# A change to a kernel

A Trainium2 kernel in raw Bass. Each change is traced through the code before it is run; then its result is given, and at the end why.

## The inputs

The reference program's inputs, by name, type and shape:

~~~text
x: float32 [4, 512, 512]
ctx_2048: float32 [4, 64, 512]
mask_BxSxS2_ff0: float32 [4, 512, 64]
g_xattn: float32 [2]
g_ffn: float32 [2]
L0_xattn_wq: float32 [512, 2048]
L0_xattn_wk: float32 [512, 512]
L0_xattn_wv: float32 [512, 512]
L0_xattn_wo: float32 [2048, 512]
L0_xattn_wk_ctx: float32 [512, 512]
L0_xattn_wv_ctx: float32 [512, 512]
L0_xattn_q_norm_w: float32 [128]
L0_xattn_k_norm_w: float32 [128]
L0_ffn_gate_w: float32 [16, 512]
L0_ffn_w_gate: float32 [16, 512, 352]
L0_ffn_w_up: float32 [16, 512, 352]
L0_ffn_w_down: float32 [16, 352, 512]
L0_ffn_sw_gate: float32 [512, 704]
L0_ffn_sw_up: float32 [512, 704]
L0_ffn_sw_down: float32 [704, 512]
L1_xattn_wq: float32 [512, 512]
L1_xattn_bq: float32 [512]
L1_xattn_wk: float32 [512, 512]
L1_xattn_bk: float32 [512]
L1_xattn_wv: float32 [512, 512]
L1_xattn_bv: float32 [512]
L1_xattn_wo: float32 [512, 512]
L1_xattn_bo: float32 [512]
L1_ffn_w1: float32 [2048, 512]
L1_ffn_g1: float32 [512]
L1_ffn_w2: float32 [2048, 512]
L1_ffn_g2: float32 [512]
L1_ffn_w3: float32 [512, 2048]
L1_ffn_g3: float32 [2048]
~~~

## The kernel

This version passes the check below. Parts that the changes do not touch are left out, as marked.

~~~python
from contextlib import ExitStack
import numpy as np
import concourse.bass as bass
from concourse import mybir
F32 = mybir.dt.float32
F32R = mybir.dt.float32r
BF16 = mybir.dt.bfloat16
F16 = mybir.dt.float16
I32 = mybir.dt.int32
ALU = mybir.AluOpType
ACT = mybir.ActivationFunctionType
AX = mybir.AxisListType
P = 128
B = 4
L = 512
D = 512
KD = D // P
NT = B * L // P
BT = L // P
T = 64
HD = 128
KVH = 4
GH = 4
KEYS = T + L
E = 16
TOPK = 4
I = 352
IS = 704
CAP = 256
# ... lines 30 to 42 left out
        self.eng, self.sem, self.before, self.count = eng, sem, 0, 0
    def base(self, before):
        self.before, self.count = before, 0
# ... lines 46 to 50 left out
class Scope:
    def __init__(self, nc, ctx, stage):
        self.nc, self.ctx, self.stage, self.sems = nc, ctx, stage, []
# ... lines 54 to 57 left out
    def sb(self, name, shape, dt=F32):
        return self.ctx.enter_context(self.nc.sbuf_tensor(f"{self.stage}_{name}", shape, dt))
    def ps(self, name, shape, dt=F32):
        return self.ctx.enter_context(self.nc.psum_tensor(f"{self.stage}_{name}", shape, dt))
    def sem(self, name):
        self.sems.append(self.nc.alloc_semaphore(f"{self.stage}_{name}"))
        return self.sems[-1]
def hold(eng):
    eng.nop(nofuse=True)
def mm3(pe, out, lhs_hi, lhs_lo, rhs_hi, rhs_lo, first, last):
    pe.matmul(out, lhs_hi, rhs_lo, start=first, stop=False)
    pe.matmul(out, lhs_lo, rhs_hi, start=False, stop=False)
    return pe.matmul(out, lhs_hi, rhs_hi, start=False, stop=last)
def attention0_stage(nc, x, ident, tri, gates, xT, xh, xl, next_weights, next_loaded, xn_dram, x_in, ctx_in, wq_in, wk_in, wv_in, wo_in, wkc_in, wvc_in, qw_in, kw_in, g_xattn, g_ffn,
# ... lines 72 to 170 left out
    with ExitStack() as ctx:
        s_ = Scope(nc, ctx, "a0")
        raw = s_.sb("raw", [P, KD, 512])
# ... lines 174 to 199 left out
        ssc, msc, src = (s_.sb(n, [P, 2, KVH]) for n in ("ssc", "msc", "src"))
# ... lines 201 to 219 left out
        S = s_.ps("S", [P, 4, 512])
        TR = s_.ps("TR", [P, 2, 512])
# ... lines 222 to 250 left out
        SPLIT = KEYS // 2
        def pair(t, h):
            at = 0 if keys(t) <= 512 else 512 - SPLIT
            return S[:, 2 * (h % 2):2 * (h % 2) + 2].rearrange("p a n -> p (a n)")[:, at:at + keys(t)]
        def tok(t):
# ... lines 256 to 258 left out
        def rows(kt):
            return T if kt == 0 else P
        with nc.Block() as block:
            @block.sync
            def _(sp):
                def load_pair(g, dst, first_in, second_in, sem):
                    for a, src in enumerate((first_in, second_in)):
                        sp.dma_start(dst[:, :, a], src[:, bass.ds(g * HD, HD)].rearrange("(k p) n -> p k n", p=P)).then_inc(sem, 16)
                def load_q(g):
                    sp.dma_start(raw[:], wq_in[:, bass.ds(g * GH * HD, GH * HD)].rearrange("(k p) n -> p k n", p=P)).then_inc(raw_loaded, 16)
                def load_o(g):
                    sp.dma_start(raw[:], wo_in[bass.ds(g * GH * HD, GH * HD), :].rearrange("(k p) n -> p k n", p=P)).then_inc(raw_loaded, 16)
# ... lines 271 to 292 left out
                sp.dma_start(ident[:], consts["ident"]).then_inc(ident_loaded, 16)
# ... lines 294 to 325 left out
                for s in range(SLOTS):
# ... lines 327 to 346 left out
                    for i in range(3):
# ... lines 348 to 352 left out
                        if (s, i) in TERNS:
                            n = TERNS[s, i]
                            sp.wait_ge(piece_used, PIECES + n + 1)
                            store_tern(n)
# ... lines 357 to 365 stand in the diff
                        sp.wait_ge(total_stored, 16)
                        sp.dma_start(pw[:, 0, 0:3 * P], total_dram.rearrange("p j -> (p j)").partition_broadcast(P)).then_inc(total_loaded, 16)
                        sp.wait_ge(mean_ready, 1)
                        load_piece(PIECES)
# ... lines 370 to 379 left out
            def _(act):
                act.wait_ge(ident_loaded, 16)
                act.activation(ident_b[:], ident[:], ACT.Copy).then_inc(half_ready, 1)
                def do(name, i, s, m):
                    if name == "z":
                        act.wait_ge(ctx_turned, i + 1)
                        act.activation(ctxT[i], TR[:, TR_USE["Z", i, 0][0]].rearrange("p (k t) -> p k t", k=KD),
                                       ACT.Copy).then_inc(ctx_copied, 1)
                    if name == "r" and s < SLOTS and row(s, 5, i) is not None:
                        t = row(s, 5, i)
                        act.wait_ge(xn_turned, t + 1)
                        act.activation(xT[:, :, tok(t)], TR[:, TR_USE["R", t, 0][0]].rearrange("p (k t) -> p k t", k=KD),
                                       ACT.Copy).then_inc(xT_ready, 1)
                    if name == "u" and (s == BEGIN or s % PERIOD == PERIOD - 3):
                        t = 0 if s == BEGIN else s + 3
                        if live(t, 0):
                            act.wait_ge(wkv_loaded, 32 * (t // PERIOD + 1))
                            until(act, kv_full, tile, t - 1, m)
                            act.activation(wkvh[:], wkv.rearrange("p k a n -> p k (a n)"), ACT.Copy).then_inc(kvh_ready, 1)
# ... lines 399 to 403 left out
                    if name == "h":
                        act.wait_ge(ck_turned, i + 1)
                        act.activation(kcT[:, i], TR[:, TR_USE["H", i, 0][0]].rearrange("p (h n) -> p h n", h=KVH), ACT.Copy).then_inc(ck_copied, 1)
                    if name == "d":
                        act.wait_ge(cv_full, i + 1)
                        act.activation(vc[:, i], A[:, A_USE["G", i, 0][0]], ACT.Copy).then_inc(cv_copied, 1)
# ... lines 410 to 412 left out
                    if name == "L" and s == SLOTS:
                        act.wait_ge(xT_ready, PERIOD + BT)
                        for k in (0, 2):
                            act.activation(xh[:, k:k + 2], xT[:, k:k + 2, 0:L], ACT.Copy).then_inc(xh_ready, 1)
                    if name == "w" and (s == BEGIN or s % PERIOD in (1, PERIOD - 2)):
                        part = 1 if s % PERIOD == 1 else 0
                        t = 0 if s == BEGIN else s + (2, -1)[part]
                        if live(t, 0):
                            until(act, raw_loaded, loads(part), t, m)
                            until(act, (q_full, wo_full)[part], (tile, opened)[part], t - 1, m)
                            for k in range(KD):
                                act.activation(whi[:, part, k], raw[:, k], ACT.Copy).then_inc(whi_ready, 1)
# ... lines 425 to 428 left out
                    if name == "x" and live(s, 3):
# ... lines 430 to 433 left out
                        act.activation(xch[:, t % 2], xT[:, :, tok(t)], ACT.Copy).then_inc(xhi_ready, 1)
# ... lines 435 to 446 left out
                    if name == "g" and live(s, -1):
                        t = s - 1
                        until(act, p_turned, turn(i), t, m)
                        act.activation(pT[0:rows(i), i % 2], TR[0:rows(i), TR_USE["P", t, i][0]], ACT.Copy).then_inc(pT_ready, 1)
                    if name == "o" and live(s, -1):
                        t = s - 1
                        until(act, o_full, tile, t, m)
                        act.activation(oth[:], A[:, A_USE["V", t, 0][0]], ACT.Copy).then_inc(o_hi, 1)
                    if name == "k" and live(s, 1):
                        t = s + 1
                        until(act, k_turned, tile, t, m)
                        act.activation(kT[:, par(t), key_cols(t)], TR[:, TR_USE["K", t, 0][0], 0:P], ACT.Copy).then_inc(kT_ready, 1)
                    if name == "t" and live(s, 1):
                        t = s + 1
                        until(act, q_turned, tile, t, m)
                        act.activation(qT[:, t % 2], TR[:, TR_USE["T", t, 0][0]], ACT.Copy).then_inc(qT_ready, 1)
                    if name == "v" and live(s, 2):
# ... lines 464 to 468 left out
                        act.activation(vf[:, par(t), 1 + t % BT], bank[:, HD:2 * HD], ACT.Copy).then_inc(kv_act, 1)
# ... lines 470 to 478 left out
            def _(ve):
                ve.memset(mhalf[:], -0.5).then_inc(tab_ready, 1)
                ve.memset(heps[:], HD * 1e-6).then_inc(tab_ready, 1)
                def do(name, i, s, m):
# ... lines 483 to 494 left out
                    if name == "X" and row(s, 5, i) is not None:
# ... lines 496 to 502 left out
                        ve.tensor_scalar(xn[:, u], x[:, t % PERIOD], mv[:, u, 0:1], rstd[:, u:u + 1], ALU.subtract, ALU.mult).then_inc(xn_ready, 1)
                    if name == "r":
# ... lines 505 to 507 left out
                        ve.tensor_copy(xT[:, :, tok(t)], S[:, i].rearrange("p (k t) -> p k t", k=KD)).then_inc(xT_ready, 1)
                    if name == "L" and s == SLOTS + 1:
                        for n, k in enumerate((0, 2)):
                            ve.wait_ge(xh_ready, n + 1)
                            ve.tensor_tensor(xl[:, k:k + 2], xT[:, k:k + 2, 0:L], xh[:, k:k + 2].bitcast(F32), ALU.subtract).then_inc(xl_ready, 1)
# ... lines 513 to 516 left out
                    if name == "u":
                        ve.wait_ge(kvh_ready, 1)
                        ve.tensor_tensor(wkvl[:], wkv.rearrange("p k a n -> p k (a n)"), wkvh[:].bitcast(F32), ALU.subtract).then_inc(kvl_ready, 1)
# ... lines 520 to 550 left out
                    if name == "j" and (s, i) in TERNS:
# ... lines 552 to 559 left out
                        ve.scalar_tensor_tensor(tern[:, u], pw[:, u], thr[:, j:j + 1], below, ALU.is_gt, ALU.subtract).then_inc(piece_used, 1)
# ... lines 561 to 600 left out
            def _(pool):
                pool.wait_ge(tab_ready, 2)
                def do(name, i, s, m):
# ... lines 604 to 607 left out
                    if name == "w" and (s == BEGIN or s % PERIOD in (1, PERIOD - 2)):
                        part = 1 if s % PERIOD == 1 else 0
                        t = 0 if s == BEGIN else s + (2, -1)[part]
                        if live(t, 0):
                            for k in range(KD):
                                until(pool, whi_ready, chunk(part, k), t, m)
                                pool.tensor_tensor(wlo[:, part, k], raw[:, k], whi[:, part, k].bitcast(F32),
                                                   ALU.subtract).then_inc(wlo_ready, 1)
                    if name == "x" and live(s, 3):
                        t = s + 3
                        until(pool, xhi_ready, tile, t, m)
                        pool.tensor_tensor(xcl[:, t % 2], xT[:, :, tok(t)], xch[:, t % 2].bitcast(F32), ALU.subtract).then_inc(xlo_ready, 1)
# ... lines 620 to 636 left out
                    if name == "u" and s % PERIOD == PERIOD - 3:
                        t = s + 3
                        if live(t, 0):
                            pool.wait_ge(kvh_ready, t // PERIOD + 1)
                            pool.tensor_tensor(wkvl[:], wkv.rearrange("p k a n -> p k (a n)"), wkvh[:].bitcast(F32), ALU.subtract).then_inc(kvl_ready, 1)
                    if name == "c":
# ... lines 643 to 645 left out
                        pool.tensor_tensor(src[:, i], msc[:, i], mhalf[:, 0:KVH], ALU.pow).then_inc(ck_rs, 1)
                        pool.wait_ge(ck_done, i + 1)
                        pool.wait_ge(ck_rs, i + 1)
                        pool.tensor_tensor(kc[:, i], kc[:, i], src[:, i].unsqueeze(2).broadcast_to([P, KVH, HD]), ALU.mult).then_inc(ck_ready, 1)
                walk(pool, POOL_ORDER, do)
            @block.tensor
            def _(pe):
# ... lines 653 to 665 left out
                        sem, count = {"P": (pT_ready, turn(before[2])), "T": (qT_ready, tile), "K": (kT_ready, tile),
                                      "Z": (ctx_copied, tile), "R": (xT_ready, tile), "H": (ck_copied, tile)}[before[0]]
                        until(pe, sem, count, before[1], m)
                    return TR[:, bank]
                def do(name, i, s, m):
# ... lines 671 to 711 left out
                    if name == "S":
# ... lines 713 to 720 left out
                        pieces = [(0, nk)] if nk <= 512 else [(0, SPLIT), (SPLIT, nk)]
# ... lines 722 to 724 left out
                    if name == "W":
# ... lines 726 to 730 left out
                        bank, hq = A[:, A_USE["W", t, 0][0]], slice(i * P, (i + 1) * P)
                        last = mm3(pe, bank, oth[:, hq], otl[:, hq], whi[:, 1, i], wlo[:, 1, i], i == 0, i == GH - 1)
                        if i == GH - 1:
                            last.then_inc(wo_full, 1)
                    if name == "k":
# ... lines 736 to 741 left out
                        for k in (2 * i, 2 * i + 1):
                            last = mm3(pe, bank, xch[:, t % 2, k], xcl[:, t % 2, k], wkvh[:, k], wkvl[:, k], k == 0, k == KD - 1)
                        if i == 1:
                            last.then_inc(kv_full, 1)
                    if name == "q":
# ... lines 747 to 750 left out
                        last = mm3(pe, A[:, A_USE["q", t, 0][0]], xch[:, t % 2, i], xcl[:, t % 2, i], whi[:, 0, i], wlo[:, 0, i],
# ... lines 752 to 754 left out
                    if name == "P":
# ... lines 756 to 761 left out
                        for h in range(GH):
                            last = pe.transpose(bank[:, h * P:(h + 1) * P], pr[t % 2][:, h, c0:c0 + P], ident[:])
                        last.then_inc(p_turned, 1)
                    if name == "V":
# ... lines 766 to 771 left out
                        r, nkt = slice(0, rows(i)), t % BT + 2
# ... lines 773 to 775 left out
                    if name == "K":
                        until(pe, q_ready, tile, t, m)
                        bank = bank_of_TR("K", t, 0, s, m)
                        pe.transpose(bank[:, 0:P], qa[:, t % 2, GH], ident[:]).then_inc(k_turned, 1)
                    if name == "T":
                        until(pe, q_ready, tile, t, m)
                        bank = bank_of_TR("T", t, 0, s, m)
                        for h in range(GH):
                            last = pe.transpose(bank[:, h * P:(h + 1) * P], qa[:, t % 2, h], ident[:])
                        last.then_inc(q_turned, 1)
                walk(pe, PE_ORDER, do)
def ffn0_front_stage(nc, x, ident, tri, gates, xT, xh, xl, w_loaded, gate_in, consts, sd_in, ex_raw, ex_loaded, ex_weights,
                     xn_dram, y_dram, y_stored, ids, slot_weight, xg, gathered):
    IT = [P] * 5 + [IS - 5 * P]
# ... lines 790 to 795 stand in the diff
    ES = E * NS
    PARTS = 5
# ... lines 798 to 805 stand in the diff
        dl = s.sb("dl", [R0, NI, D], F32R)
        midh, midl = (s.sb(q, [P, NI, L], F32R) for q in ("midh", "midl"))
        raw = [xT[:, :, L + z * IS:L + (z + 1) * IS] for z in range(2)]
        sil, mid = (s.sb(q, [P, 2, L]) for q in ("sil", "mid"))
        gw = sil[0:E, 0]
        parts_raw = sil[:, 1, 0:NT * TOPK * PARTS]
# ... lines 812 to 835 left out
        choice = [[xT[:, 2 * u + z, 0:NT * ES * PARTS // 4].bitcast(BF16).rearrange("p (t s v) -> p t s v", t=NT // 2, s=ES)
                   for z in range(2)] for u in range(2)]
        GB = s.ps("GB", [P, 2, 512])
        UB = s.ps("UB", [P, 2, 512])
        DN = s.ps("DN", [P, 2, 512])
        LG = s.ps("LG", [P, 512])
# ... lines 842 to 848 stand in the diff
        x_hi, x_lo, gu_full, silu_done, mid_done, mid_hi, mid_lo, dn_full, x_done = (s.sem(q) for q in (
            "x_hi", "x_lo", "gu_full", "silu_done", "mid_done", "mid_hi", "mid_lo", "dn_full", "x_done"))
        centred, exp_done, mask_ready, rank_ready, rows_ready, found_ready, ids_ready = (s.sem(q) for q in (
            "centred", "exp_done", "mask_ready", "rank_ready", "rows_ready", "found_ready", "ids_ready"))
        flat = lambda t: t[:].rearrange("p t e -> p (t e)")
# ... lines 854 to 860 stand in the diff
                sp.dma_start(gw, gate_in).then_inc(gw_loaded, 16)
                sp.dma_start(numbers[:], consts["numbers"].partition_broadcast(P)).then_inc(r_loaded, 16)
# ... lines 863 to 869 stand in the diff
                def store_norm(i):
                    sp.wait_ge(xn_ready, i - BT + 1)
                    sp.dma_start(xn_dram[i * P:(i + 1) * P, :], ring[:, i % RING]).then_inc(stored[i % RING], 16)
                for i in range(BT, NT):
                    store_norm(i)
                for i in range(NT):
                    if i == NT - BT:
                        sp.wait_ge(gu_full, NI * B)
# ... lines 878 to 895 left out
            def _(pe):
                def turn(i):
                    pe.wait_ge(xn_ready, i - BT + 1)
                    if i >= BT + 2:
                        pe.wait_ge(copied, i - BT - 1)
                    for k in range(KD):
                        last = pe.transpose(DN[:, i % 2, k * P:(k + 1) * P], ring[:, i % RING, k * P:(k + 1) * P], ident[:])
                    last.then_inc(turned, 1)
                def logits(i):
                    if i >= BT:
                        pe.wait_ge(copied, i - BT + 1)
                    for k in range(KD):
# ... lines 908 to 939 stand in the diff
                    for t in range(NT - 1):
                        later = NT - 1 - t
                        last = pe.matmul(R[:, (t + 1) * E:NE].rearrange("p (t e) -> p t e", e=E), ones_b[:],
                                         mask_b[:, t:t + 1].broadcast_to([P, later, E]), start=False, stop=later == 1)
                    last.then_inc(rank_ready, 1)
                def collect(j):
                    pe.wait_ge(rows_ready, j + 1)
                    for t in range(NT):
                        last = pe.matmul(R[:, NE:NE + ES * PARTS], at_slot[:, j % 2, t],
# ... lines 949 to 964 stand in the diff
                                turn(i)
                            for i in late(t - 2) if t > 1 else ():
                                logits(i)
                        if b == 2 and t in (2, 4):
                            collect(t // 2 - 1)
# ... lines 970 to 981 stand in the diff
            def _(act):
                def copy(i):
                    act.wait_ge(turned, i - BT + 1)
                    if i == BT:
                        act.wait_ge(w_lo, 2 * KD)
                    act.activation(xT[:, :, i * P:(i + 1) * P], DN[:, i % 2].rearrange("p (k t) -> p k t", k=KD),
                                   ACT.Copy).then_inc(copied, 1)
# ... lines 989 to 998 stand in the diff
                        if b == 0 and t > 0:
# ... lines 1000 to 1018 stand in the diff
                        act.wait_ge(copied, NT - BT)
                        act.wait_ge(centred, 1)
                        act.activation(flat(pm), flat(lg), ACT.Exp).then_inc(exp_done, 1)
# ... lines 1022 to 1024 left out
            def _(ve):
# ... lines 1026 to 1038 left out
                def norm_rows(i):
                    ve.wait_ge(rstd_ready, i - BT + 1)
                    if i >= BT + RING:
                        ve.wait_ge(turned, i - BT - RING + 1)
# ... lines 1043 to 1051 stand in the diff
                    ve.tensor_tensor(dl[q, r], rawd[q, r], dh[q, r].bitcast(F32), ALU.subtract).then_inc(d_lo, 1)
                def split_x(b):
                    ve.wait_ge(x_hi, b)
                    ve.tensor_tensor(xl[:], xT[:, :, b * L:(b + 1) * L], xh[:].bitcast(F32), ALU.subtract).then_inc(x_lo, 1)
# ... lines 1056 to 1064 stand in the diff
                def route_centre():
                    for r in range(RING):
                        ve.wait_ge(stored[r], 16 * (NT - BT) // RING)
                    ve.wait_ge(turned, NT - BT)
# ... lines 1069 to 1072 left out
                    ve.tensor_tensor(lg[:], lg[:], spread(red), ALU.subtract).then_inc(centred, 1)
# ... lines 1074 to 1097 left out
                def route_positions():
                    step(ve.tensor_tensor_scan(flat(pos), ones[:], flat(mask), 0.0, ALU.mult, ALU.add))
                    step(ve.tensor_tensor(pos[:], pos[:], mask[:], ALU.subtract))
                    ve.wait_ge(r_loaded, 48)
                    step(ve.tensor_tensor(pos[:], pos[:], toff.unsqueeze(2).broadcast_to([P, NT, E]), ALU.subtract))
                def route_slots():
                    ve.wait_ge(rank_ready, 1)
                    step(ve.tensor_copy(flat(rank), R[:, 0:NE]))
# ... lines 1106 to 1109 left out
                    step(ve.scalar_tensor_tensor(flat(part), flat(part), NOWHERE, flat(valid), ALU.subtract, ALU.mult))
# ... lines 1111 to 1119 left out
                def route_parts():
                    for v in range(2, PARTS):
                        src = at_weight if v == 2 else rest
                        step(ve.tensor_copy(parts[:, :, :, v], src[:]))
                        if v + 1 < PARTS:
                            step(ve.tensor_tensor(rest[:], src[:], parts[:, :, :, v], ALU.subtract))
                def route_partition(j):
                    if j >= 2:
                        ve.wait_ge(found_ready, j - 1)
                    c.link(ve.tensor_tensor(at_slot[:, j % 2], slots_of.unsqueeze(1).broadcast_to([P, NT, P]),
                                            at_part[:, j].unsqueeze(2).broadcast_to([P, NT, P]), ALU.is_equal))
                def route_rows(j):
                    step(ve.tensor_tensor(at_expert[:], halves_of.unsqueeze(1).broadcast_to([P, NT, ES]),
                                          at_half[:, j].unsqueeze(2).broadcast_to([P, NT, ES]), ALU.is_equal))
                    for z in range(2):
                        ts = slice(z * NT // 2, (z + 1) * NT // 2)
                        c.link(ve.tensor_tensor(choice[j % 2][z], at_expert[:, ts].unsqueeze(3).broadcast_to([P, NT // 2, ES, PARTS]),
                                                parts[:, j, ts].unsqueeze(2).broadcast_to([P, NT // 2, ES, PARTS]), ALU.mult))
                    c.order()
                    ve.sem_inc(rows_ready, 1)
                def route_table():
                    ve.wait_ge(found_ready, TOPK)
                    step(ve.tensor_copy(found[:].rearrange("p s v -> p (s v)"), R[:, NE:NE + ES * PARTS]))
# ... lines 1143 to 1149 left out
                    ve.tensor_copy(ids[:], number[:]).then_inc(ids_ready, 1)
                ve.memset(mhalf[:], -0.5).then_inc(half_ready, 1)
                for j in range(2):
                    for k in range(KD):
# ... lines 1154 to 1159 stand in the diff
                            for i in late(t):
                                norm_sums(i)
                            for i in late(t):
                                norm_rows(i)
                        if (b, t) == (0, 0):
                            ve.wait_ge(r_loaded, 48)
                            ve.wait_ge(gw_turned, 1)
# ... lines 1167 to 1171 left out
                            ve.sem_inc(parts_taken, 1)
# ... lines 1173 to 1182 left out
                            if t == 5:
                                route_positions()
                        if b == 2:
                            if t in (0, 1, 3):
# ... lines 1187 to 1201 stand in the diff
                            route_slots()
                        if b == 1:
                            route_choice(i)
                        if (b, i) == (1, BT - 1):
# ... lines 1206 to 1208 left out
def expert_parts(side):
    gu = KD * I
    return (side[:, 0:gu].rearrange("p (k n) -> p k n", k=KD), side[:, gu:2 * gu].rearrange("p (k n) -> p k n", k=KD),
            side[:, 2 * gu:2 * gu + EXPERT_TILES * D].rearrange("p (k n) -> p k n", k=EXPERT_TILES))
def load_expert(sp, raw, loaded, e, wg_in, wu_in, wd_in):
    g, up, d = expert_parts(raw)
    for dst, src in ((g, wg_in), (up, wu_in)):
        sp.dma_start(dst, src[bass.ds(e, 1)].rearrange("o (k p) n -> p (o k) n", p=P)).then_inc(loaded, 16)
# ... lines 1217 to 1220 left out
def experts_stage(nc, ident, xn_dram, y_dram, y_stored, wg_in, wu_in, wd_in, raw, loaded, ids, slot_weight, xg, gathered, eo, added, load_next,
                  homes, attention, x, mean, at, gates, mask_in, att_loaded, x_loaded):
    IT = [(0, 128), (128, 128), (256, 96)]
    NI = len(IT)
    NS = CAP // P
    GU = KD * I
    FULL = 2 * GU + (NI - 1) * D
    TAIL = IT[-1][1]
    NW = 3
    with ExitStack() as ctx:
        s = Scope(nc, ctx, "e")
        whi, wlo, xgh, xgl, sil, midh, midl = homes["sbuf"]
        TR, GUP, MID, DN = homes["psum"]
        mid = MID[:, :, 0:CAP]
# ... lines 1235 to 1239 left out
        kvT = raw[:, 0, 0:2 * KD * D].rearrange("p (w k n) -> p w k n", w=2, k=KD)
        ones, nbig = raw[:, 0, 2 * KD * D:2 * KD * D + P], raw[:, 0, 2 * KD * D + P:2 * KD * D + P + 1]
        wi = raw[:, 1, 0:2 * KD * D].rearrange("p (w o n) -> p w o n", w=2, o=KD)
# ... lines 1243 to 1250 left out
        *w_loaded, ctx_loaded, bias_loaded = att_loaded
# ... lines 1252 to 1258 left out
        gu_full, silu_done, mid_done, mid_hi, mid_lo = (s.sem(q) for q in ("gu_full", "silu_done", "mid_done", "mid_hi", "mid_lo"))
        dn_full, dn_copied = s.sem("dn_full"), s.sem("dn_copied")
        def pieces(j):
            if j < 2:
                return [(slice(0, P), slice(j * GU, (j + 1) * GU))]
            return [(slice(0, P), slice(2 * GU, FULL)), (slice(0, TAIL), slice(FULL, FULL + D))]
        with nc.Block() as block:
            @block.sync
            def _(sp):
# ... lines 1268 to 1273 left out
                sp.wait_ge(dn_full, NS * E)
# ... lines 1275 to 1278 left out
                for b in range(B):
                    sp.dma_start(x[:, b * BT:(b + 1) * BT, :],
                                 y_dram[b * L:(b + 1) * L].rearrange("(t p) d -> p t d", p=P)).then_inc(x_loaded[b], 16)
                sp.wait_ge(mask_loaded, 16)
            @block.gpsimd
            def _(pool):
# ... lines 1285 to 1291 left out
                def split_lo(e):
                    for j in (1,) if e == 0 else range(2):
                        pool.wait_ge(whi_ready, NW * e + j + 1)
                        pool.wait_ge(gu_lo, 2 * e + j)
                        for q, cs in pieces(j):
                            pool.tensor_tensor(wlo[e % 2][q, cs], raw[q, e % 2, cs], whi[e % 2][q, cs].bitcast(F32),
                                               ALU.subtract).then_inc(gu_lo, 1)
# ... lines 1299 to 1315 left out
                pool.wait_ge(dn_full, NS * (E - 1))
# ... lines 1317 to 1319 left out
                for side in range(2):
                    pool.memset(vbd[side * T:(side + 1) * T, :, :, 2 * D1 + side], 1.0).then_inc(const_ready, 1)
                add(E - 1)
            @block.tensor
            def _(pe):
# ... lines 1325 to 1337 left out
                def att_turn(n):
                    if n == 0:
                        pe.wait_ge(ctx_loaded, 16)
                    if n in (2, 2 + KD):
                        pe.wait_ge(w_loaded[n // (2 + KD)], 16)
# ... lines 1343 to 1347 left out
                def keys(o):
                    if o == 0:
                        for n in (3, 5):
                            wait_copy(n)
                        pe.wait_ge(mid_done, NI * E)
# ... lines 1353 to 1374 left out
                for e in range(E):
                    u = e % 2
                    gh, uh, dh = expert_parts(whi[u])
                    gl, ul, dl = expert_parts(wlo[u])
                    pe.wait_ge(x_lo, e + 1)
                    for t, (i0, rows) in enumerate(IT):
                        n = NI * e + t
                        if n >= 2:
                            pe.wait_ge(mid_done, n - 1)
                        for side, (wh, wl) in enumerate(((gh, gl), (uh, ul))):
                            if t == 0:
                                pe.wait_ge(gu_lo, 2 * e + side + 1)
# ... lines 1387 to 1396 left out
                    for t in range(NS):
                        if e >= 1:
                            pe.wait_ge(dn_copied, NS * (e - 1) + t + 1)
                        for k, (i0, rows) in enumerate(IT):
                            if t == 0:
                                pe.wait_ge(mid_lo, NI * e + k + 1)
                            tok = slice(t * P, (t + 1) * P)
# ... lines 1404 to 1497 left out
            def _(ve):
                def split_x(e):
                    ve.wait_ge(x_hi, e + 1)
                    for t in range(NS):
                        tok = slice(t * P, (t + 1) * P)
# ... lines 1503 to 1534 left out
                def values(t):
# ... lines 1536 to 1538 left out
                    for half in range(2):
                        src = vs[half * T:(half + 1) * T, t].rearrange("p (j s d) -> p j s d", s=2, d=D1)
# ... lines 1541 to 1604 left out
def attention1_ffn1_homes(nc, kept, right, sb):
    def at_right(name, shape, dt=F32):
        return right.enter_context(nc.sbuf_tensor(name, shape, dt, side="right"))
# ... lines 1608 to 1638 left out
def attention1_ffn1_stage(nc, x, x_loaded, ident, gates, wT, sq, bq, gsw, gbo, mask, kbd, vbd, g12, g3, w12T, w3T, at, out, prefetch, homes):
# ... lines 1640 to 1699 left out
    with ExitStack() as ctx:
# ... lines 1701 to 1730 left out
        with nc.Block() as block:
            @block.sync
            def _(sp):
                prefetch(sp, turned)
                out_rows = out.rearrange("b t d -> (b t) d")
# ... lines 1736 to 2138 left out
def build(nc, a, consts, out):
    with ExitStack() as ctx:
        def sb(scope, name, shape, dt=F32):
            return scope.enter_context(nc.sbuf_tensor(name, shape, dt))
        x = sb(ctx, "x_res", [P, NT, D])
        ident = sb(ctx, "ident_f32", [P, P])
        tri = sb(ctx, "tri_f32", [P, P])
        gates = sb(ctx, "gates", [P, 4])
        mean, at = sb(ctx, "mean", [P, 3]), sb(ctx, "at", [P, 3])
# ... lines 2148 to 2153 left out
        RAW, OUT = [P, 2, 2 * KD * I + EXPERT_TILES * D], [P, 2, CAP // P, D]
        with nc.sbuf_tensor("expert_out", OUT, F32, side="right") as eo, nc.sbuf_tensor("expert_raw", RAW, F32, side="right") as raw:
            pass
        rows = ctx.enter_context(ExitStack())
        xT = rows.enter_context(nc.sbuf_tensor("xT", [P, KD, B * L], F32, side="right"))
        xh, xl = (rows.enter_context(nc.sbuf_tensor(q, [P, KD, L], F32R, side="right")) for q in ("xh", "xl"))
# ... lines 2160 to 2169 left out
        with ExitStack() as layer:
# ... lines 2171 to 2192 left out
            bridge.enter_context(nc.sbuf_tensor("expert_out_kept", OUT, F32, side="right"))
            bridge.enter_context(nc.sbuf_tensor("expert_raw_kept", RAW, F32, side="right"))
            with ExitStack() as experts:
                HALVES, TURNED, MIDDLE = [P, 2 * KD * I + EXPERT_TILES * D], [P, 2, KD, CAP], [P, 2, EXPERT_TILES, CAP]
                pairs = [[sb(experts, f"e_w{half}{u}", HALVES, F32R) for half in ("hi", "lo")] for u in range(2)]
                xgh, xgl = (sb(experts, f"e_xg{half}", TURNED, F32R) for half in "hl")
                sil = sb(experts, "e_sil", [P, 2, CAP])
                midh, midl = (sb(experts, f"e_mid{half}", MIDDLE, F32R) for half in "hl")
                psum = [experts.enter_context(nc.psum_tensor(f"e_{q}", shape, F32)) for q, shape in (
# ... lines 2202 to 2214 left out
            w12T = [weights.enter_context(nc.sbuf_tensor(f"w12T{j}", [P, KD, F1], BF16, side="right")) for j in range(2)]
# ... lines 2216 to 2267 left out
~~~

## The check

Each version is built for the chip and then run in the instruction-level simulator with its race detector on. The run must end, and the outputs must be finite and agree with the reference within bounds. A version can fail by a data race, a semaphore race, a deadlock, NaN or inf, wrong values, a read of memory that it has not written, or a refusal by the build. The simulator fills memory that was never written with NaN and refuses most reads of bytes that still belong to an earlier tile.

## Change 1, to the kernel above

~~~diff
--- before.py
+++ after.py
@@ -357,9 +357,12 @@
                             load_piece(PIECES + n + 2)
                     if s == NEXT_WEIGHTS_SLOT:
                         sp.wait_ge(xlo_ready, s + 4)
-                        for j, src in enumerate(next_weights):
+                        for j, (src, pieces) in enumerate(zip(next_weights, ([(0, IS)], [(IS // P * P, IS), (0, IS // P * P)]))):
                             for k in range(KD):
-                                sp.dma_start(xT[:, k, L + j * IS:L + (j + 1) * IS], src[k * P:(k + 1) * P]).then_inc(next_loaded[j][k], 16)
+                                at = L + j * IS
+                                for lo, hi in pieces:
+                                    sp.dma_start(xT[:, k, at:at + hi - lo], src[k * P:(k + 1) * P, lo:hi]).then_inc(next_loaded[j][k], 16)
+                                    at += hi - lo
                     if s == TOTAL_SLOT:
                         sp.wait_ge(total_ready, 1)
                         sp.dma_start(total_dram, thr[:]).then_inc(total_stored, 16)
@@ -790,6 +793,9 @@
     AT = [sum(IT[:j]) for j in range(len(IT))]
     NI = len(IT)
     R0 = IT[0]
+    LAST = NI - 1
+    TAIL = IT[LAST]
+    UP = slice(TAIL, 2 * TAIL)
     NE = NT * E
     RING = 4
     NS = CAP // P
@@ -798,8 +804,7 @@
     NOWHERE = 999.0
     with ExitStack() as ctx:
         s = Scope(nc, ctx, "m")
-        gh, gl, uh, ul = (ctx.enter_context(nc.sbuf_tensor(f"m_{q}", [P, KD, IS], F32R, side="right"))
-                          for q in ("gh", "gl", "uh", "ul"))
+        guh, gul = (ctx.enter_context(nc.sbuf_tensor(f"m_{q}", [P, KD, 2 * IS], F32R, side="right")) for q in ("guh", "gul"))
         dh = s.sb("dh", [R0, NI, D], F32R)
         with ExitStack() as early:
             rawd = early.enter_context(nc.sbuf_tensor("m_landing", [R0, NI, D], F32))
@@ -842,7 +847,7 @@
         R = s.ps("R", [P, 512])
         d_loaded, gw_loaded, r_loaded = s.sem("d_loaded"), s.sem("gw_loaded"), s.sem("r_loaded")
         w_hi, w_lo, d_hi, d_lo = s.sem("w_hi"), s.sem("w_lo"), s.sem("d_hi"), s.sem("d_lo")
-        parts_taken = s.sem("parts_taken")
+        parts_taken, tail_hi, d_copied, clear_ready = s.sem("parts_taken"), s.sem("tail_hi"), s.sem("d_copied"), s.sem("clear_ready")
         half_ready, dve, var_ready, rstd_ready, xn_ready = (s.sem(q) for q in ("half_ready", "dve", "var_ready", "rstd_ready", "xn_ready"))
         stored = [s.sem(f"stored{r}") for r in range(RING)]
         turned, copied, gw_turned, gw_ready, lg_ready = (s.sem(q) for q in ("turned", "copied", "gw_turned", "gw_ready", "lg_ready"))
@@ -854,7 +859,11 @@
         def late(t):
             return (BT + 2 * t, BT + 2 * t + 1)
         def down_pieces():
-            return [(slice(0, R0), slice(0, 3)), (slice(0, R0), slice(3, NI - 1)), (slice(0, IT[-1]), slice(NI - 1, NI))]
+            return [(slice(0, R0), slice(0, 3)), (slice(0, R0), slice(3, LAST)), (slice(0, TAIL), slice(LAST, NI))]
+        def out_rows(t):
+            return slice(0, IT[t]) if t < LAST else UP
+        def side(j):
+            return slice(j * IS, (j + 1) * IS)
         with nc.Block() as block:
             @block.sync
             def _(sp):
@@ -863,7 +872,8 @@
                 sp.dma_start(spare[:], consts["spare"]).then_inc(r_loaded, 16)
                 sp.dma_start(parts_raw, consts["parts"]).then_inc(r_loaded, 16)
                 sp.dma_start(rawd[:, 0:NI - 1], sd_in[0:AT[-1]].rearrange("(k p) n -> p k n", p=R0)).then_inc(d_loaded, 16)
-                sp.dma_start(rawd[0:IT[-1], NI - 1], sd_in[AT[-1]:IS]).then_inc(d_loaded, 16)
+                for rows in (slice(0, TAIL), UP):
+                    sp.dma_start(rawd[rows, LAST], sd_in[AT[LAST]:IS]).then_inc(d_loaded, 16)
                 for t in range(NS):
                     for rows in (xn_dram, y_dram):
                         sp.dma_start(rows[(NT + t) * P:(NT + t + 1) * P, :], consts["pad"]).then_inc(y_stored, 16)
@@ -908,32 +918,51 @@
                         last = pe.matmul(LG[:, i * E:(i + 1) * E], xT[:, k, i * P:(i + 1) * P], gwT[:, k], start=k == 0, stop=k == KD - 1)
                     if i == NT - 1:
                         last.then_inc(lg_ready, 1)
+                def turn_gates():
+                    pe.wait_ge(gw_loaded, 16)
+                    for k in range(KD):
+                        last = pe.transpose(R[:, k * E:(k + 1) * E], gw[:, k * P:(k + 1) * P], ident[0:E, 0:E])
+                    last.then_inc(gw_turned, 1)
                 def gate_up(b, t):
                     n = NI * b + t
                     if t == 0 and b > 0:
                         pe.wait_ge(x_lo, b)
                     if n >= 2:
                         pe.wait_ge(mid_done, n - 1)
-                    cs = slice(AT[t], AT[t] + IT[t])
-                    for j, (bank, wh, wl) in enumerate(((GB, gh, gl), (UB, uh, ul))):
+                    if t == LAST:
+                        cs = slice(AT[t], AT[t] + P)
                         for k in range(KD):
-                            if n == 0:
-                                pe.wait_ge(w_lo, j * KD + k + 1)
-                            last = mm3(pe, bank[0:IT[t], t % 2], wh[:, k, cs], wl[:, k, cs], xh[:, k], xl[:, k], k == 0, k == KD - 1)
+                            last = mm3(pe, GB[:, t % 2], guh[:, k, cs], gul[:, k, cs], xh[:, k], xl[:, k], k == 0, k == KD - 1)
+                    else:
+                        for j, bank in enumerate((GB, UB)):
+                            cs = slice(AT[t] + j * (IS + TAIL), AT[t] + j * (IS + TAIL) + P)
+                            for k in range(KD):
+                                if n == 0:
+                                    pe.wait_ge(w_lo, j * KD + k + 1)
+                                last = mm3(pe, bank[:, t % 2], guh[:, k, cs], gul[:, k, cs], xh[:, k], xl[:, k], k == 0, k == KD - 1)
+                            if n == 0 and j == 0:
+                                turn_gates()
                     last.then_inc(gu_full, 1)
                 def down(b, i):
                     n = BT * b + i
                     if n >= 2:
                         pe.wait_ge(x_done, n - 1)
+                    else:
+                        pe.wait_ge(copied, NT - BT - 1 + n)
                     tok = slice(i * P, (i + 1) * P)
                     for k in range(NI):
                         if i == 0:
                             pe.wait_ge(mid_lo, NI * b + k + 1)
+                        if i == 0 and k == LAST:
+                            pe.wait_ge(tail_hi, b + 1)
                         if n == 0 and k == 0:
                             pe.wait_ge(d_lo, len(down_pieces()))
-                        last = mm3(pe, DN[:, i % 2], midh[0:IT[k], k, tok], midl[0:IT[k], k, tok], dh[0:IT[k], k], dl[0:IT[k], k],
-                                   k == 0, k == NI - 1)
-                    last.then_inc(dn_full, 1)
+                            pe.wait_ge(d_copied, 1)
+                            pe.wait_ge(clear_ready, 1)
+                        if k < LAST:
+                            mm3(pe, DN[:, i % 2], midh[:, k, tok], midl[:, k, tok], dh[:, k], dl[:, k], k == 0, False)
+                    pe.matmul(DN[:, i % 2], midl[:, LAST, tok], dl[:, LAST], start=False, stop=False)
+                    pe.matmul(DN[:, i % 2], midh[:, LAST, tok], dl[:, LAST], start=False, stop=True).then_inc(dn_full, 1)
                 def ranks():
                     pe.wait_ge(mask_ready, 1)
                     pe.matmul(R[:, 0:NE], tri_b[:], flat(mask_b), start=True, stop=False)
@@ -949,16 +978,13 @@
                                          choice[j % 2][2 * t // NT][:, t % (NT // 2)].rearrange("p s v -> p (s v)"),
                                          start=j == 0 and t == 0, stop=j == TOPK - 1 and t == NT - 1)
                     last.then_inc(found_ready, 1)
-                pe.wait_ge(gw_loaded, 16)
-                for k in range(KD):
-                    last = pe.transpose(R[:, k * E:(k + 1) * E], gw[:, k * P:(k + 1) * P], ident[0:E, 0:E])
-                last.then_inc(gw_turned, 1)
                 for b in range(B):
                     for t in range(NI):
                         gate_up(b, t)
                         if (b, t) == (0, 0):
                             pe.wait_ge(gw_ready, 1)
-                            for i in range(BT):
+                        if b == 0 and t < 2:
+                            for i in (2 * t, 2 * t + 1):
                                 logits(i)
                         if b == 0:
                             for i in late(t - 1) if t > 0 else ():
@@ -970,12 +996,15 @@
                     if b == 0:
                         for i in late(NI - 1):
                             turn(i)
-                        for i in (*late(NI - 2), *late(NI - 1)):
+                        for i in late(NI - 2):
                             logits(i)
                     if b == 1:
                         ranks()
                     for i in range(BT):
                         down(b, i)
+                        if (b, i) == (0, 0):
+                            for r in late(NI - 1):
+                                logits(r)
                         if b == 2 and i in (0, 2):
                             collect(2 + i // 2)
             @block.scalar
@@ -989,10 +1018,10 @@
                 def split_x(b):
                     act.wait_ge(gu_full, NI * b)
                     act.activation(xh[:], xT[:, :, b * L:(b + 1) * L], ACT.Copy).then_inc(x_hi, 1)
-                for j, hi in enumerate((gh, uh)):
+                for j in range(2):
                     for k in range(KD):
-                        act.wait_ge(w_loaded[j][k], 16)
-                        act.activation(hi[:, k], raw[j][:, k], ACT.Copy).then_inc(w_hi, 1)
+                        act.wait_ge(w_loaded[j][k], 16 * (j + 1))
+                        act.activation(guh[:, k, side(j)], raw[j][:, k], ACT.Copy).then_inc(w_hi, 1)
                 for b in range(B):
                     for t in range(NI):
                         n = NI * b + t
@@ -1000,19 +1029,23 @@
                             for i in late(t - 1):
                                 copy(i)
                         if n == 1:
-                            act.wait_ge(d_loaded, 32)
+                            act.wait_ge(d_loaded, 48)
                             for q, r in down_pieces():
                                 act.activation(dh[q, r], rawd[q, r], ACT.Copy).then_inc(d_hi, 1)
+                            act.activation(dl[UP, LAST], rawd[UP, LAST], ACT.Copy).then_inc(d_copied, 1)
                         act.wait_ge(gu_full, n + 1)
                         if n >= 2:
                             act.wait_ge(mid_done, n - 1)
                         if n == 1:
                             act.wait_ge(parts_taken, 1)
-                        act.activation(sil[0:IT[t], t % 2], GB[0:IT[t], t % 2], ACT.Silu).then_inc(silu_done, 1)
+                        r = out_rows(t)
+                        act.activation(sil[r, t % 2], GB[0:IT[t], t % 2], ACT.Silu).then_inc(silu_done, 1)
                         if t == 0 and b > 0:
                             act.wait_ge(dn_full, BT * b)
                         act.wait_ge(mid_done, n + 1)
-                        act.activation(midh[0:IT[t], t], mid[0:IT[t], t % 2], ACT.Copy).then_inc(mid_hi, 1)
+                        act.activation(midh[r, t], mid[r, t % 2], ACT.Copy).then_inc(mid_hi, 1)
+                        if t == LAST:
+                            act.activation(midh[0:TAIL, t], mid[r, t % 2], ACT.Copy).then_inc(tail_hi, 1)
                     if b == 0:
                         for i in late(NI - 1):
                             copy(i)
@@ -1043,9 +1076,8 @@
                         ve.wait_ge(stored[i % RING], 16 * ((i - BT) // RING))
                     ve.tensor_scalar(ring[:, i % RING], x[:, i], mv[:, i % 2, 0:1], rstd[:, i % 2], ALU.subtract, ALU.mult).then_inc(xn_ready, 1)
                 def split_weight(j, k):
-                    hi, lo = ((gh, gl), (uh, ul))[j]
                     ve.wait_ge(w_hi, KD * j + k + 1)
-                    ve.tensor_tensor(lo[:, k], raw[j][:, k], hi[:, k].bitcast(F32), ALU.subtract).then_inc(w_lo, 1)
+                    ve.tensor_tensor(gul[:, k, side(j)], raw[j][:, k], guh[:, k, side(j)].bitcast(F32), ALU.subtract).then_inc(w_lo, 1)
                 def split_down(n):
                     q, r = down_pieces()[n]
                     ve.wait_ge(d_hi, n + 1)
@@ -1056,9 +1088,10 @@
                 def group(b, t):
                     n = NI * b + t
                     ve.wait_ge(silu_done, n + 1)
-                    ve.tensor_tensor(mid[0:IT[t], t % 2], UB[0:IT[t], t % 2], sil[0:IT[t], t % 2], ALU.mult).then_inc(mid_done, 1)
+                    r, up = out_rows(t), GB if t == LAST else UB
+                    ve.tensor_tensor(mid[r, t % 2], up[r, t % 2], sil[r, t % 2], ALU.mult).then_inc(mid_done, 1)
                     ve.wait_ge(mid_hi, n + 1)
-                    ve.tensor_tensor(midl[0:IT[t], t], mid[0:IT[t], t % 2], midh[0:IT[t], t].bitcast(F32), ALU.subtract).then_inc(mid_lo, 1)
+                    ve.tensor_tensor(midl[r, t], mid[r, t % 2], midh[r, t].bitcast(F32), ALU.subtract).then_inc(mid_lo, 1)
                 def add(n):
                     ve.wait_ge(dn_full, n + 1)
                     ve.scalar_tensor_tensor(x[:, n], DN[:, n % 2], gates[:, 1:2], x[:, n], ALU.mult, ALU.add).then_inc(x_done, 1)
@@ -1154,6 +1187,7 @@
                         split_weight(j, k)
                 ve.wait_ge(gw_turned, 1)
                 ve.tensor_copy(gwT[:], R[:, 0:KD * E].rearrange("p (k e) -> p k e", k=KD)).then_inc(gw_ready, 1)
+                ve.memset(midl[0:TAIL, LAST].bitcast(F32), 0.0).then_inc(clear_ready, 1)
                 for b in range(B):
                     for t in range(NI):
                         if b == 0:
@@ -1187,15 +1221,15 @@
                                 route_partition((t + 1) // 2)
                             if t in (0, 2, 4):
                                 route_rows(t // 2)
-                            if t == 5:
-                                route_partition(3)
-                                route_rows(3)
                     if b == 0:
                         route_centre()
                     if b + 1 < B:
                         split_x(b + 1)
                     for i in range(BT):
                         add(BT * b + i)
+                        if (b, i) == (2, 0):
+                            route_partition(3)
+                            route_rows(3)
                         if (b, i) == (0, 0):
                             route_probabilities()
                         if (b, i) == (1, 0):
~~~

### Trace

1. Hunks, in order.
 - attention0 sync: the `next_weights` loads; for j=1 each k becomes two DMAs, columns 640:704 then 0:640, on `next_loaded[1][k]`.
 - Constants `LAST`=5, `TAIL`=64, `UP`=64:128.
 - `gh, gl, uh, ul` become `guh, gul` [P,4,1408].
 - New semaphores `tail_hi`, `d_copied`, `clear_ready`; helpers `out_rows`, `side`.
 - `rawd` tail rows loaded twice.
 - PE: `turn_gates` moved inside the first `gate_up`; tail tile fused in GB; `down` tail is two matmuls; logits moved.
 - ACT: waits of 16*(j+1) and 48; copies to `dl[UP]` and `midh[0:TAIL]`.
 - VE: `group` rows and bank, memset of `midl`, routing step 3 moved after add(8).

2. Weight layout. For j=1 the base is L+704. Piece (640,704) lands at 0..63 of that side and (0,640) at 64..703. In `guh`, side 1 spans 704..1407, so up column c<640 sits at 768+c. `AT[t] + j*(IS+TAIL)` gives 768 for t=0, 896 for t=1 and 1280..1407 for t=4, which ends exactly at the edge. The tail slice 640..767 holds gate 640..703 and then up 640..703. GB rows 0..63 are therefore gate and rows 64..127 up, as `group` and the silu read them.

3. Could the split be read before it lands? Each `next_loaded[1][k]` ends at 32 and ACT waits `16 * (j + 1)` = 32; side 0 ends at 16. Only the full total meets the wait, so two DMAs sharing the semaphore do no harm. Similarly `d_loaded` gets three DMAs and the wait is 48. The buffer sizes are equal: 2*4*1408*4 bytes against 4*4*704*4.

4. Does moving `turn_gates` expose `gw`, which is `sil[0:E, 0]`? The first silu into `sil[:,0]` waits `gu_full` 1, put on the last UB matmul, issued after the transposes. TensorE matmuls complete in program order, as the Trainium skill's tensor engine page states, so the read is over. For a cycle: PE needs w_lo 1..4, then gw_loaded, then w_lo 5..8. VE does all eight splits before it waits `gw_turned`. None arises. The UB group opens only after R is written, in another bank.

5. Logits: (0,0) does 0,1 after gw_ready; (0,1) does 2,3. These read xT columns 0:512, not the landing area. Turns run 4,5 at t=1 up to 12,13 at t=5, then 14,15 at the end. Logits 12,13 follow, then `down(0,0)`, then logits 14,15. All 16 are covered and `lg_ready` is on 15.

6. DN reuse. `down(0,0)` writes bank 0, last used by turn(14), whose copy is the 11th; the wait is 16-4-1+0 = 11. `down(0,1)` writes bank 1, last used by turn(15), the 12th copy; the wait is 12. Both match. From n=2 on, x_done governs the bank.

7. Is there a deadlock now that lg_ready comes after `down(0,0)`? VE's `route_centre` needs all logits (its exact wait is left out), and PE needs d_lo 3, mid_lo 6, tail_hi 1, d_copied and clear_ready. ACT gives tail_hi in its n=5 pass and d_copied at n=1. clear_ready precedes the VE loop. The calls of `split_down` are in left-out lines, but add(0) already needs them. From `route_centre()` through `split_x` to `add` the lines are printed and hold no such call, so they stand in the t loop, ahead of route_centre. ACT reaches copies 14,15 before it waits on `centred`. `down(0,2)` wants x_done 1, which VE gives after logits 15. The chain advances.

8. Tail arithmetic. ACT writes silu(GB[0:64,1]) to sil[64:128,1]. VE multiplies GB[64:128,1] by it: one PSUM input and one SBUF input. `midh[UP,5]` is the high part, `midh[0:64,5]` the same values, `midl[UP,5]` the low part and `midl[0:64,5]` zero. `dl[0:64,5]` is the low weight from split_down; `dl[64:128,5]` is the rounded weight. Matmul one gives 0*d_lo + mid_lo*d_hi. Matmul two gives mid_hi*d_lo + mid_hi*d_hi. Those are the three terms of mm3.

9. Initialised bytes: `dh[64:128,5]` is unwritten, yet dh is read only for k<5. `dl` is allocated directly after the `early` scope closes, so it may share rawd's bytes. The copy `dl[UP, LAST]` from `rawd[UP, LAST]` is then same-element in place after wait 48, and split_down touches rows 0:64 only. The midl zeros come from the memset, and no later group writes rows 0:64 of index 5. PE waits clear_ready.

10. Is the memset legal? It goes through `.bitcast(F32)` on VectorE into SBUF. The Trainium skill does not say whether a builder check wants an F32R producer for matmul operands; zero is exact in either form. Some build risk stays.

11. Overwrite hazards. `midh[0:64,5]` in pass b+1 is written after ACT waited dn_full 4(b+1) at t=0. The tail copy reads mid[UP,1]; VE rewrites mid[:,1] at n+2, after silu_done n+3, from a later ACT instruction on a strict FIFO queue. For GB[:,1], PE at n+2 waits mid_done n+1, which covers the tail multiply. ACT and VE never share that bank at once: VE waits silu_done, and ACT's next GB[:,1] read follows new matmuls. Quadrants: VE's two SBUF inputs in the midl subtract both start at 64.

12. Group flags in down: start at k=0, `False` for stop in mm3, and the last midh matmul stops. The intervening logits are in LG and come after stop.

13. Routing step 3. At b=2, VE runs add(8) on dn_full 9, then route_partition(3) waits found_ready 2, given by collect(1) at t=4. Writes go to at_slot[:,1] and choice[1], last read by collect(1). PE runs down(2,0), collect(2) on rows_ready 3, down(2,1), down(2,2) on x_done 9 (already given by add(8)), then collect(3) on rows_ready 4. No circle forms. collect(3) precedes gate_up of b=3, so the later gu_full 24 wait still covers xT.

14. Names: `at` and `pieces` become local to attention0's sync function. Whether views in lines 812 to 835 lie over midl cannot be seen. Three more semaphores are allocated; their total cannot be formed.

15. Weighing: no printed line yields a fault. The riskiest new access is the full 128-row read of midl and dl at LAST, closed by `clear_ready`, `d_copied`, `mid_lo` and `d_lo`. What remains is the memset's dtype and unseen aliases. The forecast is a pass.

Verdict before the run: it passes the check (chance of passing: 82 in 100).

### Result

The version passed the check. It also gave the right result on a Trainium2 chip.

## Why change 1 passed

A near version failed with a data race:

~~~text
PsumBankConflict: PSUM bank conflict (core 0): Activation READ(m_DN) and the earlier PE WRITE(m_DN) both use PSUM bank 4, partitions 0-31, and nothing orders them: the earlier instruction is PE instruction #4675 and engine Activation is only synchronized with PE instructions through #4660.
Prior Instruction I-13021 :  PE Matmult out=[dt.float32@m_DN_set:[[1024, 128], [1, 512]]] in=[dt.float32r@m_dh_set:[[3072, 128], [1, 512]], dt.float32r@m_midh_set:[[3072, 128], [1, 128]]] start_tensor_calc=False stop_tensor_calc=False tile_size=(128, 128) tile_position=(0, 0) 
[cut]
~~~

From that version to this one:

~~~diff
--- before.py
+++ after.py
@@ -948,4 +948,6 @@
                     if n >= 2:
                         pe.wait_ge(x_done, n - 1)
+                    else:
+                        pe.wait_ge(copied, NT - BT - 1 + n)
                     tok = slice(i * P, (i + 1) * P)
                     for k in range(NI):
~~~

The place most easily broken is the reuse of `DN`. The change moves `logits(14)` and `logits(15)` behind `down(0, 0)`. Where they stood before, their `pe.wait_ge(copied, i - BT + 1)` (11 and 12) also kept `down` off `DN` until ACT had copied turns 14 and 15. Now the last logits before `down(0, 0)` are 12 and 13, which reach only `copied` 10. `tail_hi` and `mid_lo` do not help, since ACT issues copies 14 and 15 after its `tail_hi` copy and after the `mid_hi` copy that `mid_lo` follows. Turn 14 used `DN[:, 0]`, the half that `down(0, 0)` writes. `pe.wait_ge(copied, NT - BT - 1 + n)` gives 11, the copy of turn 14.

The near version lacks exactly this branch. Its message names an Activation read and a PE write of `m_DN` in PSUM bank 4, unordered. The PE operands `m_dh` and `m_midh` identify a matmul of `down`. The read is likely the copy of turn 14. For n=1, `logits(15)` already waits `copied` 12, so the branch is needed at n=0.

The deciding rule is the Trainium skill's PSUM page: two engines in one bank and quadrant at once raise an error and can return wrong data. The message applies it by bank and partitions. Harm from the near version on a chip: not run. This version was right in the simulator and on the chip.

The trace in hindsight. The forecast was right. Step 6 decided it: bank 0, turn 14, eleventh copy, wait 11. It did not say that the moved logits had carried this order before, and step 15 named the `midl`/`dl` read as riskiest.

Step 9 is false in "dh is read only for k<5": `split_down` also reads `dh[0:64, 5]`; rows 64:128 of that index stay unread, so its conclusion holds.

Step 7 inferred the place of the `split_down` calls, which are in left-out lines, and step 14 left aliases open. The passes settle step 10's build doubt about the memset, the semaphore total, and, for these runs, any harm from unseen aliases.

To carry over. When work is moved past a PSUM write on the same engine, list the waits that moved with it and check whether one of them also kept that write off a bank another engine was still reading; here a new wait of the right count must replace it.
